# Ordering of the shared x0 PSUM tile between the early top-layer batches and the base tiles on ScalarE

A Trainium2 kernel in raw Bass, reviewed for correctness before it was run.

## The reference

~~~python
import numpy as np
import jax
import jax.numpy as jnp
def _softmax(x, axis=-1):
    return jax.nn.softmax(x, axis=axis)
def _gelu(x):
    return jax.nn.gelu(x, approximate=True)
def _silu(x):
    return jax.nn.silu(x)
def _sigmoid(x):
    return jax.nn.sigmoid(x)
def _layernorm(x, axis=-1, eps=1e-05):
    m = jnp.mean(x, axis=axis, keepdims=True)
    v = jnp.var(x, axis=axis, keepdims=True)
    return (x - m) / jnp.sqrt(v + eps)
def _scatter_add(tgt, idx, src, axis=0):
    return tgt.at[idx].add(src)
def _segment_sum(src, seg, n):
    return jax.ops.segment_sum(src, seg, n)
kernel_name = 'mk_dlrm_tower_d1_rec_r8_58edbe'
def setup_inputs(seed: int=0):
    np.random.seed(seed)
    _w = jnp.asarray
    def _rec_inputs():
        import jax
        import jax.numpy as jnp
        _tk = jax.random.key(seed)
        dense_ctx = jax.random.normal(jax.random.fold_in(_tk, 190), (1024, 16), jnp.float32)
        ids = jnp.stack([jax.random.randint(jax.random.fold_in(_tk, 200 + f), (1024,), 0, v, jnp.int32) for f, v in enumerate([1000, 1000, 1000, 1250, 12500, 125000, 125000, 1250, 1000, 1250, 1250, 125000, 1000, 1000, 12500, 125000, 12500, 125000, 125000, 12500, 1250, 1000, 125000, 1000, 1000, 12500, 1250, 1000, 12500, 1000, 1000, 1000])], axis=1)
        tbl_0 = 0.05 * jax.random.normal(jax.random.fold_in(_tk, 500 + 0), (1000, 16), jnp.float32)
        tbl_1 = 0.05 * jax.random.normal(jax.random.fold_in(_tk, 500 + 1), (1000, 16), jnp.float32)
        tbl_2 = 0.05 * jax.random.normal(jax.random.fold_in(_tk, 500 + 2), (1000, 16), jnp.float32)
        tbl_3 = 0.05 * jax.random.normal(jax.random.fold_in(_tk, 500 + 3), (1250, 16), jnp.float32)
        tbl_4 = 0.05 * jax.random.normal(jax.random.fold_in(_tk, 500 + 4), (12500, 16), jnp.float32)
        tbl_5 = 0.05 * jax.random.normal(jax.random.fold_in(_tk, 500 + 5), (125000, 16), jnp.float32)
        tbl_6 = 0.05 * jax.random.normal(jax.random.fold_in(_tk, 500 + 6), (125000, 16), jnp.float32)
        tbl_7 = 0.05 * jax.random.normal(jax.random.fold_in(_tk, 500 + 7), (1250, 16), jnp.float32)
        tbl_8 = 0.05 * jax.random.normal(jax.random.fold_in(_tk, 500 + 8), (1000, 16), jnp.float32)
        tbl_9 = 0.05 * jax.random.normal(jax.random.fold_in(_tk, 500 + 9), (1250, 16), jnp.float32)
        tbl_10 = 0.05 * jax.random.normal(jax.random.fold_in(_tk, 500 + 10), (1250, 16), jnp.float32)
        tbl_11 = 0.05 * jax.random.normal(jax.random.fold_in(_tk, 500 + 11), (125000, 16), jnp.float32)
        tbl_12 = 0.05 * jax.random.normal(jax.random.fold_in(_tk, 500 + 12), (1000, 16), jnp.float32)
        tbl_13 = 0.05 * jax.random.normal(jax.random.fold_in(_tk, 500 + 13), (1000, 16), jnp.float32)
        tbl_14 = 0.05 * jax.random.normal(jax.random.fold_in(_tk, 500 + 14), (12500, 16), jnp.float32)
        tbl_15 = 0.05 * jax.random.normal(jax.random.fold_in(_tk, 500 + 15), (125000, 16), jnp.float32)
        tbl_16 = 0.05 * jax.random.normal(jax.random.fold_in(_tk, 500 + 16), (12500, 16), jnp.float32)
        tbl_17 = 0.05 * jax.random.normal(jax.random.fold_in(_tk, 500 + 17), (125000, 16), jnp.float32)
        tbl_18 = 0.05 * jax.random.normal(jax.random.fold_in(_tk, 500 + 18), (125000, 16), jnp.float32)
        tbl_19 = 0.05 * jax.random.normal(jax.random.fold_in(_tk, 500 + 19), (12500, 16), jnp.float32)
        tbl_20 = 0.05 * jax.random.normal(jax.random.fold_in(_tk, 500 + 20), (1250, 16), jnp.float32)
        tbl_21 = 0.05 * jax.random.normal(jax.random.fold_in(_tk, 500 + 21), (1000, 16), jnp.float32)
        tbl_22 = 0.05 * jax.random.normal(jax.random.fold_in(_tk, 500 + 22), (125000, 16), jnp.float32)
        tbl_23 = 0.05 * jax.random.normal(jax.random.fold_in(_tk, 500 + 23), (1000, 16), jnp.float32)
        tbl_24 = 0.05 * jax.random.normal(jax.random.fold_in(_tk, 500 + 24), (1000, 16), jnp.float32)
        tbl_25 = 0.05 * jax.random.normal(jax.random.fold_in(_tk, 500 + 25), (12500, 16), jnp.float32)
        tbl_26 = 0.05 * jax.random.normal(jax.random.fold_in(_tk, 500 + 26), (1250, 16), jnp.float32)
        tbl_27 = 0.05 * jax.random.normal(jax.random.fold_in(_tk, 500 + 27), (1000, 16), jnp.float32)
        tbl_28 = 0.05 * jax.random.normal(jax.random.fold_in(_tk, 500 + 28), (12500, 16), jnp.float32)
        tbl_29 = 0.05 * jax.random.normal(jax.random.fold_in(_tk, 500 + 29), (1000, 16), jnp.float32)
        tbl_30 = 0.05 * jax.random.normal(jax.random.fold_in(_tk, 500 + 30), (1000, 16), jnp.float32)
        tbl_31 = 0.05 * jax.random.normal(jax.random.fold_in(_tk, 500 + 31), (1000, 16), jnp.float32)
        _rk = jax.random.fold_in(_tk, 7)
        W_top1 = 0.0693375 * jax.random.normal(jax.random.fold_in(_tk, 801), (208, 512), jnp.float32)
        W_top2 = 0.0441942 * jax.random.normal(jax.random.fold_in(_tk, 802), (512, 256), jnp.float32)
        W_top3 = 0.0625 * jax.random.normal(jax.random.fold_in(_tk, 803), (256, 1), jnp.float32)
        b_top1 = jnp.zeros((512,), jnp.float32)
        b_top2 = jnp.zeros((256,), jnp.float32)
        return (dense_ctx, ids, tbl_0, tbl_1, tbl_2, tbl_3, tbl_4, tbl_5, tbl_6, tbl_7, tbl_8, tbl_9, tbl_10, tbl_11, tbl_12, tbl_13, tbl_14, tbl_15, tbl_16, tbl_17, tbl_18, tbl_19, tbl_20, tbl_21, tbl_22, tbl_23, tbl_24, tbl_25, tbl_26, tbl_27, tbl_28, tbl_29, tbl_30, tbl_31, W_top1, b_top1, W_top2, b_top2, W_top3)
    dense_ctx, ids, tbl_0, tbl_1, tbl_2, tbl_3, tbl_4, tbl_5, tbl_6, tbl_7, tbl_8, tbl_9, tbl_10, tbl_11, tbl_12, tbl_13, tbl_14, tbl_15, tbl_16, tbl_17, tbl_18, tbl_19, tbl_20, tbl_21, tbl_22, tbl_23, tbl_24, tbl_25, tbl_26, tbl_27, tbl_28, tbl_29, tbl_30, tbl_31, W_top1, b_top1, W_top2, b_top2, W_top3 = _rec_inputs()
    def _L0_rec_setup():
        import jax, jax.numpy as jnp
        import numpy as np
        B, M, D = (2048, 32, 16)
        LAYERS = [64, 64, 64]
        key = jax.random.key(seed)
        ks = jax.random.split(key, 4)
        inp = {'embeddings': jax.random.normal(ks[0], (B, M, D), dtype=jnp.float32)}
        hk_1 = M
        for i, hk in enumerate(LAYERS):
            scale = (2.0 / (M * hk_1 + hk)) ** 0.5
            inp[f'W{i}'] = jax.random.normal(ks[i + 1], (M, hk_1, hk), dtype=jnp.float32) * scale
            hk_1 = hk
        return inp
    _L0_rec_all = _L0_rec_setup()
    _L0_rec_in = {k: v for k, v in _L0_rec_all.items() if k in ('W0', 'W1', 'W2')}
    del _L0_rec_all
    return {'dense_ctx': dense_ctx, 'ids': ids, 'tbl_0': tbl_0, 'tbl_1': tbl_1, 'tbl_2': tbl_2, 'tbl_3': tbl_3, 'tbl_4': tbl_4, 'tbl_5': tbl_5, 'tbl_6': tbl_6, 'tbl_7': tbl_7, 'tbl_8': tbl_8, 'tbl_9': tbl_9, 'tbl_10': tbl_10, 'tbl_11': tbl_11, 'tbl_12': tbl_12, 'tbl_13': tbl_13, 'tbl_14': tbl_14, 'tbl_15': tbl_15, 'tbl_16': tbl_16, 'tbl_17': tbl_17, 'tbl_18': tbl_18, 'tbl_19': tbl_19, 'tbl_20': tbl_20, 'tbl_21': tbl_21, 'tbl_22': tbl_22, 'tbl_23': tbl_23, 'tbl_24': tbl_24, 'tbl_25': tbl_25, 'tbl_26': tbl_26, 'tbl_27': tbl_27, 'tbl_28': tbl_28, 'tbl_29': tbl_29, 'tbl_30': tbl_30, 'tbl_31': tbl_31, 'W_top1': W_top1, 'b_top1': b_top1, 'W_top2': W_top2, 'b_top2': b_top2, 'W_top3': W_top3, 'L0_rec_W0': _L0_rec_in['W0'], 'L0_rec_W1': _L0_rec_in['W1'], 'L0_rec_W2': _L0_rec_in['W2']}
def reference(dense_ctx, ids, tbl_0, tbl_1, tbl_2, tbl_3, tbl_4, tbl_5, tbl_6, tbl_7, tbl_8, tbl_9, tbl_10, tbl_11, tbl_12, tbl_13, tbl_14, tbl_15, tbl_16, tbl_17, tbl_18, tbl_19, tbl_20, tbl_21, tbl_22, tbl_23, tbl_24, tbl_25, tbl_26, tbl_27, tbl_28, tbl_29, tbl_30, tbl_31, W_top1, b_top1, W_top2, b_top2, W_top3, L0_rec_W0, L0_rec_W1, L0_rec_W2):
    import jax
    import jax.numpy as jnp
    def _L0_rec_ref(embeddings, W0, W1, W2):
        import jax, jax.numpy as jnp
        import numpy as np
        B, M, D = (2048, 32, 16)
        LAYERS = [64, 64, 64]
        x0 = embeddings
        xk = x0
        outs = []
        for W in (W0, W1, W2):
            xk = jax.nn.relu(jnp.einsum('bmd,bhd,mhk->bkd', x0, xk, W))
            outs.append(jnp.sum(xk, axis=2))
        return jnp.concatenate(outs, axis=1)
    e = jnp.stack([tbl_0[ids[:, 0]], tbl_1[ids[:, 1]], tbl_2[ids[:, 2]], tbl_3[ids[:, 3]], tbl_4[ids[:, 4]], tbl_5[ids[:, 5]], tbl_6[ids[:, 6]], tbl_7[ids[:, 7]], tbl_8[ids[:, 8]], tbl_9[ids[:, 9]], tbl_10[ids[:, 10]], tbl_11[ids[:, 11]], tbl_12[ids[:, 12]], tbl_13[ids[:, 13]], tbl_14[ids[:, 14]], tbl_15[ids[:, 15]], tbl_16[ids[:, 16]], tbl_17[ids[:, 17]], tbl_18[ids[:, 18]], tbl_19[ids[:, 19]], tbl_20[ids[:, 20]], tbl_21[ids[:, 21]], tbl_22[ids[:, 22]], tbl_23[ids[:, 23]], tbl_24[ids[:, 24]], tbl_25[ids[:, 25]], tbl_26[ids[:, 26]], tbl_27[ids[:, 27]], tbl_28[ids[:, 28]], tbl_29[ids[:, 29]], tbl_30[ids[:, 30]], tbl_31[ids[:, 31]]], axis=1)
    z = _L0_rec_ref(e, L0_rec_W0, L0_rec_W1, L0_rec_W2)
    z = z.reshape(z.shape[0], -1)
    h = jnp.concatenate([z, dense_ctx], axis=1)
    h = jnp.maximum(h @ W_top1 + b_top1, 0.0)
    h = jnp.maximum(h @ W_top2 + b_top2, 0.0)
    y = h @ W_top3
    return y
_drawn_inputs = setup_inputs
def setup_inputs(seed=0):
    import zlib
    import numpy as np
    out = dict(_drawn_inputs(seed))
    spreads = {'b_top1': (0.0, 2.0), 'b_top2': (0.0, 0.8)}
    factors = {'tbl_0': 8.0,
     'tbl_1': 8.0,
     'tbl_2': 8.0,
     'tbl_3': 8.0,
     'tbl_4': 8.0,
     'tbl_5': 8.0,
     'tbl_6': 8.0,
     'tbl_7': 8.0,
     'tbl_8': 8.0,
     'tbl_9': 8.0,
     'tbl_10': 8.0,
     'tbl_11': 8.0,
     'tbl_12': 8.0,
     'tbl_13': 8.0,
     'tbl_14': 8.0,
     'tbl_15': 8.0,
     'tbl_16': 8.0,
     'tbl_17': 8.0,
     'tbl_18': 8.0,
     'tbl_19': 8.0,
     'tbl_20': 8.0,
     'tbl_21': 8.0,
     'tbl_22': 8.0,
     'tbl_23': 8.0,
     'tbl_24': 8.0,
     'tbl_25': 8.0,
     'tbl_26': 8.0,
     'tbl_27': 8.0,
     'tbl_28': 8.0,
     'tbl_29': 8.0,
     'tbl_30': 8.0,
     'tbl_31': 8.0,
     'L0_rec_W0': 3.628,
     'L0_rec_W1': 8.0,
     'L0_rec_W2': 8.0,
     'dense_ctx': 7.79}
    for name, (base, spread) in spreads.items():
        noise = np.random.default_rng([zlib.crc32(name.encode()), seed]).standard_normal(out[name].shape)
        drawn = base * np.exp(spread * noise) if base else spread * noise
        out[name] = jnp.asarray(drawn.astype(out[name].dtype))
    for name, factor in factors.items():
        out[name] = (out[name] * factor).astype(out[name].dtype)
    return out
~~~

## The kernel before

This version failed with a data race:

~~~text
RaceCondition: Single-core race (core 0)
WRITE(x0) without proper synchronization with prior op READ(x0) which is Activation instruction #591, but this WRITE is only synchronized with Activation instructions through #590.
Prior Instruction I-2999 : ACT Activation wait:S[h1_soon_mm]>=1 out=[dt.float32@h_1_set:[[3072, 128], [1, 128]]] in=[dt.float32@x0_set:[[1024, 128], [1, 128]], dt.float32@b_1_set:[[4, 128], [1, 1]], 1, 0] func=ActivationFunctionType.Relu 
Current Instruction I-3071 : ACT Activation wait:S[prod_ready]>=96 out=[dt.float32@x0_set:[[1024, 128], [1, 1024]]] in=[dt.float32@first_set:[[1024, 128], [1, 1024]], 0, 1, 0] func=ActivationFunctionType.Copy  update:S[x0_ready]++1
~~~

~~~python
import concourse.bass as bass
from concourse import mybir
from contextlib import ExitStack
B, M, D, K = 1024, 32, 16, 64
P = 128
S = 64
N = S * D
BLK = N // 2
T = M * K // P
G = 4
GROUPS = T // G
J = 8
ROWS = 2 * M + 11
RING = 10
BUFFERS = 6
H1, H2 = 512, 256
HALVES = 2
UNITS = HALVES + (B - HALVES * S // 2) // S
LAST = UNITS - 1
COLS = B // 2
STEP = 4
RUN = P // STEP
BASE_ROW = M - 1
POOL_SLOTS = 3
GATHERS_3 = 4
GATHERS_2 = 7
def half(u):
    return u < HALVES
def width(u):
    return N // 2 if half(u) else N
def fields(u):
    return J if half(u) else 2 * J
def z_at(u):
    return u * S // 4 if half(u) else (u - HALVES // 2) * S // 2
def samples(u):
    return width(u) // (2 * D)
def pool_tiles(layer, u):
    return () if (layer, u) in ((2, 0), (3, 0), (2, 1)) else (5, 6, 7)
def steps_of(layer, u):
    if layer == 1:
        return ((0, 1), (1, 1), (2, 1), (3, 1)) if u == 0 else ((0, 2), (2, 2))
    if not pool_tiles(layer, u):
        return tuple((t, 2) for t in range(0, T, 2))
    return (0, 2), (2, 2), (4, 1), (8, 2), (10, 2), (12, 2), (14, 2)
def order_of(layer, u):
    steps = [("step", i) for i in range(len(steps_of(layer, u)))]
    pool = [("pool", i) for i in range(len(pool_tiles(layer, u)))]
    if not pool:
        return steps
    if layer == 2:
        return steps[:2] + pool[:1] + steps[2:3] + pool[1:2] + steps[3:4] + pool[2:] + steps[4:]
    return steps[:3] + pool[:1] + steps[3:4] + pool[1:2] + steps[4:5] + pool[2:] + steps[5:]
CUT = 3
CUT_ORDER = ([("step", 0), ("step", 1), ("step", 2), ("pool", 0), ("pool", 1), ("pool", 2)],
             [("step", 3), ("step", 4), ("step", 5), ("step", 6)])
def sequence():
    def every(layer, u):
        return [(layer, u, i) for i in range(len(steps_of(layer, u)))]
    yield from every(1, 0)
    for u in range(LAST):
        yield from every(2, u)
        yield from every(1, u + 1)
        if u + 1 < LAST:
            yield from every(3, u)
    yield from every(3, LAST - 1)[:CUT]
    yield from every(2, LAST)
    yield from every(3, LAST - 1)[CUT:]
    yield from every(3, LAST)
def places():
    out, owner, at, made = {}, [0] * RING, 0, 0
    for number, (layer, u, i) in enumerate(sequence()):
        count = steps_of(layer, u)[i][1]
        if at + count > RING:
            at = 0
        out[layer, u, i] = number, at, max(owner[at:at + count]), made + count
        for k in range(count):
            made += 1
            owner[at + k] = made
        at += count
    return out
def pool_places():
    order = [(layer, u) for u in range(LAST - 1) for layer in (2, 3)]
    order += [(2, LAST - 1), (3, LAST - 1), (2, LAST), (3, LAST)]
    tiles = [(layer, u, i) for layer, u in order for i in range(len(pool_tiles(layer, u)))]
    return {tile: k for k, tile in enumerate(tiles)}
def banks():
    order = [(1, 0)]
    for u in range(LAST):
        order += [(2, u), (1, u + 1), (3, u)]
    order += [(2, LAST), (3, LAST)]
    out, had = {}, {}
    for n, stage in enumerate(order):
        bank = out[2, LAST][0] if stage == (3, LAST) else n % 2
        out[stage] = bank, had.get(bank)
        had[bank] = stage
    return out
PLACES, POOL_PLACES, BANKS = places(), pool_places(), banks()
BATCH = COLS // 4
EARLY_PARTS = {5: (0, (0,)), 6: (0, (1,)), 7: (0, (2,)), 8: (0, (3,)), 9: (1, (0,)), 10: (1, (1,)), 11: (1, (2,)),
               12: (1, (3,)), 13: (2, (0,)), 14: (2, (1, 2)), 15: (2, (3,))}
SOON = 3 * BATCH
def batch_units(batch):
    return sum(1 for u in range(UNITS) if z_at(u) < (batch + 1) * BATCH)
def made(layer, u, i=-1):
    return PLACES[layer, u, i % len(steps_of(layer, u))][0] + 1
def made_group(layer, u, g):
    return max(made(layer, u, i) for i, (t, count) in enumerate(steps_of(layer, u)) if t // G == g)
def pool_units(layer, u):
    return sum(1 for v in range(u + 1) if pool_tiles(layer, v))
def used(layer, u):
    return PLACES[layer, u, len(steps_of(layer, u)) - 1][3]
def build(nc, ids0, ids, table, dense_t, w1a, w1b, wsq, w2, w3, wt1, bt1, wt2, bt2, wt3, out):
    fp32, i32 = mybir.dt.float32, mybir.dt.int32
    ALU = mybir.AluOpType
    ACT = mybir.ActivationFunctionType
    with ExitStack() as ctx:
        def sb(name, shape, dt=fp32):
            return ctx.enter_context(nc.sbuf_tensor(name, shape, dt))
        def ps(name, shape):
            return ctx.enter_context(nc.psum_tensor(name, shape, fp32))
        def sem(name):
            return ctx.enter_context(nc.semaphore(name))
        scratch_half = nc.dram_tensor("x0_scratch_half", (HALVES, ROWS, N // 2), fp32, kind="Internal").ap()
        scratch_full = nc.dram_tensor("x0_scratch", (UNITS - HALVES, ROWS, N), fp32, kind="Internal").ap()
        ids0_sb = sb("ids0_sb", [P, 2, J], i32)
        ids_sb = sb("ids_sb", [P, M - 1, J], i32)
        rows = [sb(f"rows{i}", [P, 2 * J * D]) for i in range(2)]
        xt = [sb(f"xt{i}", [P, S * D // 4]) for i in range(2)]
        spread = sb("spread", [P, BUFFERS, G * N])
        first = sb("first", [P, N])
        prod = sb("prod", [P, RING, N])
        prod_pool = sb("prod_pool", [P, POOL_SLOTS, N])
        square = sb("square", [P, N])
        x1_pool = sb("x1_pool", [P, N])
        x2_pool = sb("x2_pool", [P, N])
        relu_out = [sb(f"relu_out{i}", [P, BLK]) for i in range(2)]
        relu_out.append(relu_out[0])
        z = sb("z", [P, 3, COLS])
        w_1 = sb("w_1", [P, G, K])
        w_1b = prod_pool[:, 0, 0:G * K].rearrange("p (t k) -> p t k", k=K)
        w_sq = sb("w_sq", [M, K])
        w_2 = sb("w_2", [P, T, K])
        w_3 = sb("w_3", [P, T, K])
        b_1 = sb("b_1", [P, H1 // P])
        b_2 = sb("b_2", [P, H2 // P])
        w_top3 = sb("w_top3", [P, H2 // P])
        warm = sb("warm", [1, 1])
        w_top1 = sb("w_top1", [P, 3, H1])
        h_1 = sb("h_1", [P, H1 // P, 2, SOON])
        w_dense = [square[64 + M * g:64 + M * g + D, 0:H1] for g in range(2)]
        dense = [square[64 + M * g:64 + M * g + D, H1:H1 + COLS] for g in range(2)]
        free = (GROUPS * LAST + GROUPS) % BUFFERS
        assert free + 2 <= BUFFERS
        old = [spread[:, free:free + 2, :].rearrange("p g n -> p (g n)"),
               prod[:, :, :].rearrange("p t n -> p (t n)")]
        at = [0, 0]
        def room(i, n):
            at[i] += n
            assert at[i] <= (2 * G * N, RING * N)[i]
            return old[i][:, at[i] - n:at[i]]
        w_top2 = room(0, H1 // P * H2).rearrange("p (s n) -> p s n", n=H2)
        h_1_last = room(1, H1 // P * 2 * BATCH).rearrange("p (s g n) -> p s g n", g=2, n=BATCH)
        h_2 = room(1, H2 // P * 2 * BLK).rearrange("p (s g n) -> p s g n", g=2, n=BLK)
        y = room(1, BLK)
        acc = [ps(f"acc{i}", [P, BLK]) for i in range(2)]
        x1 = ps("x1", [P, N])
        x2 = ps("x2", [P, N])
        x0 = ps("x0", [P, N])
        ids0_in, ids_in, consts_in, tower_in = sem("ids0_in"), sem("ids_in"), sem("consts_in"), sem("tower_in")
        w_top2_in = sem("w_top2_in")
        weights_in, small_in = sem("weights_in"), sem("small_in")
        idx_ready, w1_folded = sem("idx_ready"), sem("w1_folded")
        gathered = [sem(f"gathered{i}") for i in range(2)]
        turned = sem("turned")
        scratch_in = [sem(f"scratch_in{i}") for i in range(2)]
        first_in = sem("first_in")
        tile_in = [sem(f"tile_in{t}") for t in range(G)]
        spread_in = [[sem(f"spread_in{i}_{h}") for h in range(2)] for i in range(BUFFERS)]
        x0_ready = sem("x0_ready")
        prod_ready, prod_free = sem("prod_ready"), sem("prod_free")
        pool_ready, pool_free = sem("pool_ready"), sem("pool_free")
        square_ready, square_free = sem("square_ready"), sem("square_free")
        x_ready = [sem(f"x{l + 1}_ready") for l in range(2)]
        x_pool_ready = [sem(f"x{l + 1}_pool_ready") for l in range(2)]
        relu_2_ready = sem("relu_2_ready")
        relu_1_last_ready, relu_last_ready = sem("relu_1_last_ready"), sem("relu_last_ready")
        summed = [sem(f"summed{l}") for l in range(3)]
        h1_soon_mm, h1_soon_out = sem("h1_soon_mm"), sem("h1_soon_out")
        h1_mm, h1_out, h2_mm, h2_out = sem("h1_mm"), sem("h1_out"), sem("h2_mm"), sem("h2_out")
        y_mm, y_out, stored = sem("y_mm"), sem("y_out"), sem("stored")
        def gathers_done(u):
            return 16 * sum(fields(v) for v in range(u % 2, u + 1, 2))
        def stores_done(u):
            return 32 * (u // 2 + 1)
        def tiles(u, t, n):
            q = GROUPS * u + t // G
            assert t % G + n <= G
            w = width(u)
            return spread[:, q % BUFFERS, t % G * w:(t % G + n) * w].rearrange("p (t n) -> p t n", n=w)
        def scratch(u, row, column=0):
            return scratch_half[u, row, column] if half(u) else scratch_full[u - HALVES, row, column]
        def loaded(u, t):
            if u == 0 and t < G:
                return tile_in[t], 16
            q = GROUPS * u + t // G
            return spread_in[q % BUFFERS][t % G // 2], 16 * (q // BUFFERS + (q % BUFFERS > 0))
        def x2_of(u):
            return x0 if u == LAST else x2
        def x2_pool_of(u):
            return x1_pool if u == LAST else x2_pool
        def store(engine, u):
            n = width(u) // 4
            to = scratch(u, 0)
            to = bass.AP(tensor=to.tensor, offset=to.offset, ap=[[n, P], [M * 4 * n, 2], [1, n]])
            src = xt[u % 2][:, 0:n].rearrange("p (a n) -> p a n", a=1)
            engine.dma_start(to, src.to_broadcast([P, 2, n])).then_inc(scratch_in[u % 2], 16)
        def store_wrapped(engine, u):
            n = width(u) // 4
            to = scratch(u, 2 * M)
            to = bass.AP(tensor=to.tensor, offset=to.offset, ap=[[n, 4 * (ROWS - 2 * M)], [1, n]])
            engine.dma_start(to, xt[u % 2][0:4 * (ROWS - 2 * M), 0:n]).then_inc(scratch_in[u % 2], 16)
        def side(x, blk):
            return x.rearrange("p (c g n) -> p g c n", c=4, g=2)[:, blk, :, :]
        def parts(x):
            return x.rearrange("p (c n) -> p c n", c=4)
        def to_h1(t, g):
            return x0[:, g * BLK:g * BLK + BATCH]
        def to_h1_last(t, g):
            return x2[:, g * BLK + t * BATCH:g * BLK + (t + 1) * BATCH]
        def to_h2(t, g):
            return (x1, x0)[g][:, t * BLK:(t + 1) * BLK]
        def to_y(g):
            return acc[g][M * g:M * g + 1, :]
        block = ctx.enter_context(nc.Block())
        @block.sync
        def _(sp):
            def load_first(u):
                sp.wait_ge(scratch_in[u % 2], stores_done(u))
                if u:
                    sp.wait_ge(x0_ready, u)
                n = width(u)
                src = scratch(u, BASE_ROW)
                src = bass.AP(tensor=src.tensor, offset=src.offset, ap=[[n, RUN], [4 * n, STEP], [1, n]])
                sp.dma_start(first[:, 0:n], src).then_inc(first_in, 16)
            def load(u, t, count, landed):
                src, n = scratch(u, t), width(u)
                src = bass.AP(tensor=src.tensor, offset=src.offset, ap=[[n, RUN], [8 * n, STEP], [1, count * n]])
                sp.dma_start(tiles(u, t, count).rearrange("p t n -> p (t n)"), src).then_inc(landed, 16)
            def load_group(u, g):
                sp.wait_ge(scratch_in[u % 2], stores_done(u))
                for t in (G * g, G * g + 2):
                    load(u, t, 2, loaded(u, t)[0])
            sp.dma_start(ids0_sb[:, :, :], ids0).then_inc(ids0_in, 16)
            sp.dma_start(ids_sb[:, :, :], ids).then_inc(ids_in, 16)
            sp.wait_ge(turned, 1)
            store(sp, 0)
            load_first(0)
            for t in range(G):
                load(0, t, 1, tile_in[t])
            sp.wait_ge(tile_in[1], 16)
            for g in range(1, GROUPS):
                load_group(0, g)
            load_first(1)
            for u in range(LAST):
                if u >= 1:
                    sp.wait_ge(prod_ready, made_group(3, u - 1, 2))
                load_group(u + 1, 0)
                if u < HALVES:
                    sp.wait_ge(*loaded(u + 1, 2))
                if u >= 1:
                    sp.wait_ge(prod_ready, made_group(3, u - 1, 3))
                load_group(u + 1, 1)
                sp.wait_ge(prod_ready, made_group(3, u, 0))
                sp.wait_ge(square_ready, u + 1)
                load_group(u + 1, 2)
                if 0 < u and u + 2 < UNITS:
                    load_first(u + 2)
                sp.wait_ge(prod_ready, made_group(3, u, 1))
                if pool_tiles(3, u):
                    sp.wait_ge(pool_ready, POOL_PLACES[3, u, 2] + 1)
                load_group(u + 1, 3)
                if u == 0:
                    load_first(2)
            sp.wait_ge(prod_ready, made(3, LAST - 1))
            sp.dma_start(w_top2[:, :, :], wt2.rearrange("(s p) n -> p s n", p=P)).then_inc(w_top2_in, 16)
            for g in range(2):
                sp.wait_ge(y_out, g + 1)
                sp.dma_start(out[g:g + 1, :], y[M * g:M * g + 1, :]).then_inc(stored, 16)
            sp.wait_ge(stored, 32)
        @block.gpsimd
        def _(pool):
            def gather(u, part):
                if u >= UNITS:
                    return
                if part.start == 0 and u >= 2:
                    pool.wait_ge(turned, u - 1)
                for j in range(fields(u))[part]:
                    group = u if half(u) else HALVES + 2 * (u - HALVES) + j // J
                    index = ids_sb[:, group - 1, j % J:j % J + 1] if group else ids0_sb[:, 0, j:j + 1]
                    nc.gpsimd.indirect_dma_start(
                        rows[u % 2][:, j * D:(j + 1) * D], None, table,
                        bass.IndirectOffsetOnAxis(ap=index, axis=0)).then_inc(gathered[u % 2], 16)
            def products(u, layer):
                x = x1_pool if layer == 2 else x2_pool_of(u)
                if pool_tiles(layer, u):
                    pool.wait_ge(x_pool_ready[layer - 2], pool_units(layer, u))
                for i, t in enumerate(pool_tiles(layer, u)):
                    k = POOL_PLACES[layer, u, i]
                    pool.wait_ge(*loaded(u, t))
                    if k >= POOL_SLOTS:
                        pool.wait_ge(pool_free, k - POOL_SLOTS + 1)
                    nc.gpsimd.tensor_tensor(prod_pool[:, k % POOL_SLOTS, 0:width(u)], tiles(u, t, 1)[:, 0, :],
                                            x[:, 0:width(u)], ALU.mult).then_inc(pool_ready, 1)
            pool.wait_ge(idx_ready, 1)
            gather(0, slice(0, fields(0)))
            pool.wait_ge(idx_ready, 2)
            gather(1, slice(0, fields(1)))
            gather(2, slice(0, GATHERS_2))
            for u in range(LAST - 1):
                products(u, 2)
                gather(u + 2, slice(GATHERS_2, None))
                gather(u + 3, slice(0, GATHERS_3))
                products(u, 3)
                gather(u + 3, slice(GATHERS_3, GATHERS_2))
            products(LAST - 1, 2)
            products(LAST - 1, 3)
            products(LAST, 2)
            products(LAST, 3)
        @block.vector
        def _(dve):
            def turn(u):
                dve.wait_ge(gathered[u % 2], gathers_done(u))
                if u >= 2:
                    dve.wait_ge(scratch_in[u % 2], stores_done(u - 2))
                n = fields(u) * D
                nc.vector.transpose(xt[u % 2][:, 0:n].rearrange("p (g b e) -> p g e b", b=32, e=D // 4),
                                    rows[u % 2][:, 0:n].rearrange("p (g q e) -> p g e q", q=32, e=D // 4)).then_inc(turned, 1)
            def multiply(layer, u, i, x):
                t, count = steps_of(layer, u)[i]
                _, at, free, _ = PLACES[layer, u, i]
                if layer < 3:
                    dve.wait_ge(*loaded(u, t))
                if free:
                    dve.wait_ge(prod_free, free)
                n = width(u)
                nc.vector.tensor_tensor(
                    prod[:, at:at + count, 0:n], tiles(u, t, count),
                    x[:, 0:n].rearrange("p (a n) -> p a n", a=1).to_broadcast([P, count, n]),
                    ALU.mult).then_inc(prod_ready, 1)
            def layer_1(u):
                dve.wait_ge(x0_ready, u + 1)
                for i in range(len(steps_of(1, u))):
                    multiply(1, u, i, x0)
            dve.wait_ge(ids0_in, 16)
            nc.vector.tensor_tensor(ids0_sb[:, 0, :], ids0_sb[:, 0, :], ids0_sb[:, 1, :], ALU.add).then_inc(idx_ready, 1)
            dve.wait_ge(ids_in, 16)
            nc.vector.tensor_tensor(ids_sb[:, :, :], ids_sb[:, :, :], ids0_sb[:, 1:2, :].to_broadcast([P, M - 1, J]),
                                    ALU.add).then_inc(idx_ready, 1)
            dve.wait_ge(consts_in, 48)
            nc.vector.tensor_tensor(w_1[:, :, :], w_1[:, :, :], w_1b[:, :, :], ALU.add).then_inc(w1_folded, 1)
            turn(0)
            layer_1(0)
            for u in range(LAST):
                dve.wait_ge(x_ready[0], u + 1)
                for i in range(len(steps_of(2, u))):
                    if i == 1 and u == 0:
                        turn(1)
                    multiply(2, u, i, x1)
                layer_1(u + 1)
                if 0 < u and u + 2 < UNITS:
                    turn(u + 2)
                dve.wait_ge(x_ready[1], u + 1)
                if u + 1 < LAST:
                    for i in range(len(steps_of(3, u))):
                        if i == 4 and u == 0:
                            turn(2)
                        multiply(3, u, i, x2)
            for i in range(CUT):
                multiply(3, LAST - 1, i, x2)
            dve.wait_ge(x_ready[0], LAST + 1)
            for i in range(len(steps_of(2, LAST))):
                multiply(2, LAST, i, x1)
            for i in range(CUT, len(steps_of(3, LAST - 1))):
                multiply(3, LAST - 1, i, x2)
            dve.wait_ge(x_ready[1], LAST + 1)
            for i in range(len(steps_of(3, LAST))):
                multiply(3, LAST, i, x2_of(LAST))
            dve.wait_ge(relu_last_ready, 1)
            nc.vector.tensor_reduce(z[:, 2, z_at(LAST):COLS],
                                    relu_out[2][:, :].rearrange("p (c b e) -> p b c e", c=4, e=D // 4),
                                    axis=mybir.AxisListType.XY, op=ALU.add).then_inc(summed[2], 1)
        @block.scalar
        def _(act):
            def spread_out(u, to, src):
                n = width(u) // 2
                for blk in range(2):
                    for copy in range(2):
                        last = nc.scalar.activation(side(to[K * copy:K * copy + K, 0:2 * n], blk),
                                                    parts(src[K * blk:K * blk + K, 0:n]), ACT.Relu)
                return last
            def buffer_free(u, layer):
                if layer == 0 and u > 1:
                    act.wait_ge(summed[2], u - 1)
                if layer == 2:
                    act.wait_ge(summed[0], min(u + 2, UNITS))
            def sum_kept(u, layer, src):
                buffer_free(u, layer)
                if u:
                    act.wait_ge(summed[layer], u)
                n = width(u) // 2
                per_b = src[:, 0:n].rearrange("p (c b e) -> p b c e", c=4, e=D // 4)
                to = relu_out[layer][:, 0:n].rearrange("p (b c e) -> p b c e", c=4, e=D // 4)
                for b in range(samples(u)):
                    last = nc.scalar.activation(to[:, b, :, :], per_b[:, b, :, :], ACT.Relu,
                                                accum_out=z[:, layer, z_at(u) + b:z_at(u) + b + 1])
                last.then_inc(summed[layer], 1)
            def sum_from(u, layer):
                kept = relu_out[layer][:, 0:width(u) // 2].rearrange("p (c b e) -> p b c e", c=4, e=D // 4)
                for b in range(samples(u)):
                    last = nc.scalar.activation(kept[:, b, :, :], kept[:, b, :, :], ACT.Copy,
                                                accum_out=z[:, layer, z_at(u) + b:z_at(u) + b + 1])
                last.then_inc(summed[layer], 1)
            def sum_2(u):
                act.wait_ge(relu_2_ready, u + 1)
                sum_from(u, 1)
            def early_h1(u):
                batch, parts_of = EARLY_PARTS.get(u, (0, ()))
                for t in parts_of:
                    n = sum(len(EARLY_PARTS[v][1]) for v in EARLY_PARTS if v < u) + parts_of.index(t) + 1
                    act.wait_ge(h1_soon_mm, n)
                    for g in range(2):
                        last = nc.scalar.activation(h_1[:, t, g, batch * BATCH:(batch + 1) * BATCH], to_h1(t, g), ACT.Relu,
                                                    bias=b_1[:, t:t + 1])
                    last.then_inc(h1_soon_out, 1)
            def base_tile(u):
                act.wait_ge(first_in, 16 * (u + 1))
                if u:
                    act.wait_ge(prod_ready, made(1, u - 1))
                nc.scalar.activation(x0[:, 0:width(u)], first[:, 0:width(u)], ACT.Copy).then_inc(x0_ready, 1)
            def squares(u):
                act.wait_ge(*loaded(u, 0))
                if u:
                    act.wait_ge(square_free, u)
                nc.scalar.activation(square[0:M, 0:width(u)], tiles(u, 0, 1)[0:M, 0, :],
                                     ACT.Square).then_inc(square_ready, 1)
            def stores(u):
                act.wait_ge(turned, u + 1)
                store(act, u)
                store_wrapped(act, u)
            def after_1(u):
                src = acc[BANKS[1, u][0]]
                act.wait_ge(square_free, u + 1)
                spread_out(u, x1, src).then_inc(x_ready[0], 1)
                if u < 2:
                    stores(u + 1)
                if pool_tiles(2, u):
                    spread_out(u, x1_pool, src).then_inc(x_pool_ready[0], 1)
                if u < LAST:
                    sum_kept(u, 0, src)
                else:
                    buffer_free(u, 0)
                    act.wait_ge(summed[0], LAST)
                    nc.scalar.activation(relu_out[0][:, :], src[:, :], ACT.Relu).then_inc(relu_1_last_ready, 1)
            def after_2(u):
                src = acc[BANKS[2, u][0]]
                act.wait_ge(prod_free, used(2, u))
                spread_out(u, x2_of(u), src).then_inc(x_ready[1], 1)
                if u == 0:
                    squares(1)
                if pool_tiles(3, u):
                    spread_out(u, x2_pool_of(u), src).then_inc(x_pool_ready[1], 1)
                if u:
                    act.wait_ge(summed[1], u)
                n = width(u) // 2
                nc.scalar.activation(relu_out[1][:, 0:n], src[:, 0:n], ACT.Relu).then_inc(relu_2_ready, 1)
                if 0 < u and u + 2 < UNITS:
                    stores(u + 2)
            def after_3(u):
                act.wait_ge(prod_free, used(3, u))
                src = acc[BANKS[3, u][0]]
                if u < LAST:
                    sum_kept(u, 2, src)
                else:
                    buffer_free(u, 2)
                    act.wait_ge(summed[2], LAST)
                    nc.scalar.activation(relu_out[2][:, :], src[:, :], ACT.Relu).then_inc(relu_last_ready, 1)
            act.dma_start(w_1[:, :, :], w1a).then_inc(consts_in, 16)
            act.dma_start(w_1b[:, :, :], w1b).then_inc(consts_in, 16)
            act.dma_start(w_sq[:, :], wsq).then_inc(consts_in, 16)
            act.dma_start(w_2[:, :, :], w2).then_inc(weights_in, 16)
            act.dma_start(w_3[:, :, :], w3).then_inc(weights_in, 16)
            act.dma_start(b_1[:, :], bt1.rearrange("(t p) -> p t", p=P), allow_slow_non_contiguous=True).then_inc(small_in, 16)
            act.dma_start(b_2[:, :], bt2.rearrange("(t p) -> p t", p=P), allow_slow_non_contiguous=True).then_inc(small_in, 16)
            act.dma_start(w_top3[:, :], wt3.rearrange("(t p) o -> p (t o)", p=P), allow_slow_non_contiguous=True).then_inc(small_in, 16)
            for g in range(2):
                act.dma_start(w_top1[64 * g:64 * g + K, :, :], wt1[0:3 * K, :].rearrange("(l k) n -> k l n", k=K)).then_inc(tower_in, 16)
                act.dma_start(w_dense[g], wt1[3 * K:3 * K + D, :]).then_inc(tower_in, 16)
                act.dma_start(dense[g], dense_t[g]).then_inc(tower_in, 16)
            act.wait_ge(consts_in, 48)
            nc.scalar.activation(warm[:, :], w_sq[0:1, 0:1], ACT.Relu)
            act.wait_ge(small_in, 48)
            act.wait_ge(turned, 1)
            store_wrapped(act, 0)
            base_tile(0)
            squares(0)
            after_1(0)
            for u in range(LAST):
                base_tile(u + 1)
                if u:
                    squares(u + 1)
                after_2(u)
                after_1(u + 1)
                early_h1(u)
                sum_2(u)
                if u + 1 < LAST:
                    after_3(u)
            act.wait_ge(relu_1_last_ready, 1)
            sum_from(LAST, 0)
            after_2(LAST)
            after_3(LAST - 1)
            sum_2(LAST)
            after_3(LAST)
            for t in range(H1 // P):
                for g in range(2):
                    act.wait_ge(h1_mm, 2 * t + g + 1)
                    nc.scalar.activation(h_1_last[:, t, g, :], to_h1_last(t, g), ACT.Relu, bias=b_1[:, t:t + 1]).then_inc(h1_out, 1)
            for g in range(2):
                for t in range(H2 // P):
                    act.wait_ge(h2_mm, 2 * g + t + 1)
                    nc.scalar.activation(h_2[:, t, g, :], to_h2(t, g), ACT.Relu, bias=b_2[:, t:t + 1]).then_inc(h2_out, 1)
            for g in range(2):
                act.wait_ge(y_mm, g + 1)
                nc.scalar.activation(y[M * g:M * g + 1, :], to_y(g), ACT.Copy).then_inc(y_out, 1)
        @block.tensor
        def _(pe):
            def contract(u, to, w, moving, start, stop):
                n = width(u) // 2
                for blk in range(2):
                    last = nc.tensor.matmul(parts(to[K * blk:K * blk + K, 0:n]), w, side(moving[:, 0:2 * n], blk),
                                            start=start, stop=stop)
                return last
            def bank_of(layer, u):
                bank, before = BANKS[layer, u]
                if before == (1, LAST):
                    pe.wait_ge(relu_1_last_ready, 1)
                elif before:
                    pe.wait_ge((summed[0], relu_2_ready, summed[2])[before[0] - 1], before[1] + 1)
                return acc[bank]
            def layer_1(u):
                to = bank_of(1, u)
                for i, (t, count) in enumerate(steps_of(1, u)):
                    pe.wait_ge(prod_ready, made(1, u, i))
                    at = PLACES[1, u, i][1]
                    for k in range(count):
                        contract(u, to, w_1[:, t + k, :], prod[:, at + k, :], t + k == 0, False).then_inc(prod_free, 1)
                pe.wait_ge(square_ready, u + 1)
                contract(u, to, w_sq[:, :], square[0:M, :], False, True).then_inc(square_free, 1)
            def layer(u, number, order, done=0):
                w = (w_2, w_3)[number - 2]
                to = acc[BANKS[number, u][0]] if done else bank_of(number, u)
                for kind, i in order:
                    if kind == "pool":
                        k = POOL_PLACES[number, u, i]
                        pe.wait_ge(pool_ready, k + 1)
                        contract(u, to, w[:, pool_tiles(number, u)[i], :], prod_pool[:, k % POOL_SLOTS, :], False,
                                 False).then_inc(pool_free, 1)
                        done += 1
                    else:
                        pe.wait_ge(prod_ready, made(number, u, i))
                        t, count = steps_of(number, u)[i]
                        at = PLACES[number, u, i][1]
                        for k in range(count):
                            done += 1
                            contract(u, to, w[:, t + k, :], prod[:, at + k, :], done == 1,
                                     done == T).then_inc(prod_free, 1)
                return done
            def sums_in(to, t, l, columns):
                for g in range(2):
                    own = slice(64 * g, 64 * g + K)
                    last = nc.tensor.matmul(to(t, g), w_top1[own, l, t * P:(t + 1) * P], z[own, l, columns],
                                            start=l == 0, stop=l == 2)
                return last
            def dense_in(to, t, columns):
                for g in range(2):
                    nc.tensor.matmul(to(t, g), w_dense[g][:, t * P:(t + 1) * P], dense[g][:, columns], start=False, stop=False)
            def early_h1(u):
                batch, parts_of = EARLY_PARTS.get(u, (0, ()))
                columns = slice(batch * BATCH, (batch + 1) * BATCH)
                for t in parts_of:
                    n = sum(len(EARLY_PARTS[v][1]) for v in EARLY_PARTS if v < u) + parts_of.index(t)
                    if n:
                        pe.wait_ge(h1_soon_out, n)
                    else:
                        pe.wait_ge(tower_in, 96)
                    for l in range(2):
                        pe.wait_ge(summed[l], batch_units(batch))
                        sums_in(to_h1, t, l, columns)
                    dense_in(to_h1, t, columns)
                    pe.wait_ge(summed[2], batch_units(batch))
                    sums_in(to_h1, t, 2, columns).then_inc(h1_soon_mm, 1)
            pe.wait_ge(consts_in, 48)
            pe.wait_ge(w1_folded, 1)
            layer_1(0)
            pe.wait_ge(weights_in, 32)
            for u in range(LAST):
                layer(u, 2, order_of(2, u))
                layer_1(u + 1)
                early_h1(u)
                if u + 1 < LAST:
                    layer(u, 3, order_of(3, u))
            done = layer(LAST - 1, 3, CUT_ORDER[0])
            layer(LAST, 2, order_of(2, LAST))
            layer(LAST - 1, 3, CUT_ORDER[1], done)
            layer(LAST, 3, order_of(3, LAST))
            def to_layer_2(g, t, columns, h, done):
                for s in range(H1 // P):
                    if done:
                        pe.wait_ge(h1_out, 2 * s + g + 1)
                    last = nc.tensor.matmul(to_h2(t, g)[:, columns], w_top2[:, s, t * P:(t + 1) * P], h[:, s, g, :],
                                            start=s == 0, stop=s == H1 // P - 1)
                if done:
                    last.then_inc(h2_mm, 1)
            soon, late = slice(0, SOON), slice(SOON, COLS)
            pe.wait_ge(h1_soon_out, 3 * (H1 // P))
            pe.wait_ge(w_top2_in, 16)
            for t in range(H2 // P):
                to_layer_2(0, t, soon, h_1, False)
            for t in range(H1 // P):
                for l in range(2):
                    pe.wait_ge(summed[l], UNITS)
                    sums_in(to_h1_last, t, l, late)
                dense_in(to_h1_last, t, late)
                pe.wait_ge(summed[2], UNITS)
                for g in range(2):
                    own = slice(64 * g, 64 * g + K)
                    nc.tensor.matmul(to_h1_last(t, g), w_top1[own, 2, t * P:(t + 1) * P], z[own, 2, late],
                                     start=False, stop=True).then_inc(h1_mm, 1)
            for t in range(H2 // P):
                to_layer_2(1, t, soon, h_1, False)
            for g in range(2):
                for t in range(H2 // P):
                    to_layer_2(g, t, late, h_1_last, True)
            pe.wait_ge(small_in, 48)
            for s in range(H2 // P):
                for g in range(2):
                    pe.wait_ge(h2_out, 2 * g + s + 1)
                    last = nc.tensor.matmul(to_y(g), w_top3[:, s:s + 1], h_2[:, s, g, :],
                                            start=s == 0, stop=s == H2 // P - 1)
                    if s == H2 // P - 1:
                        last.then_inc(y_mm, 1)
def kernel(**inputs):
    import numpy as np
    import concourse.bacc as bacc
    from concourse.bass_utils import run_bass_kernel_spmd
    nc = bacc.Bacc("TRN2", target_bir_lowering=False, num_devices=1)
    arrays = {}
    def give(name, a):
        arrays[name] = np.ascontiguousarray(a)
        return nc.dram_tensor(name, arrays[name].shape, mybir.dt.from_np(arrays[name].dtype),
                              kind="ExternalInput").ap()
    tables = [np.asarray(inputs[f"tbl_{i}"]) for i in range(M)]
    starts = np.cumsum([0] + [len(t) for t in tables[:-1]]).astype(np.int32)
    ids = np.asarray(inputs["ids"])
    turns = ids.reshape(M, S // 2, 4, J).transpose(2, 1, 0, 3).reshape(P, M, J)
    offsets = np.repeat(starts.reshape(4, 1, J), S // 2, axis=1).reshape(P, 1, J)
    dense = np.asarray(inputs["dense_ctx"]).T
    halves = dense[:, 0:S].reshape(D, HALVES, 2, S // 4).transpose(2, 0, 1, 3).reshape(2, D, S // 2)
    rest = dense[:, S:].reshape(D, -1, 2, S // 2).transpose(2, 0, 1, 3).reshape(2, D, COLS - S // 2)
    dense_t = np.concatenate([halves, rest], axis=2)
    w0, w1, w2 = (np.asarray(inputs[f"L0_rec_W{i}"]) for i in range(3))
    p = np.arange(P)
    i, r = p // STEP, p % STEP
    field = (i[:, None] + 8 * r[:, None] + np.arange(T)) % M
    other = ((i + 4 * r - 1) % M)[:, None] + np.zeros(G, np.int64)
    mine = field[:, 0:G]
    twice = (mine - other) % M == M // 2
    w1b = w0[other, mine]
    w1b[twice] = 0.0
    args = [give("ids0", np.concatenate([turns[:, 0:1], offsets], axis=1)),
            give("ids_rest", turns[:, 1:]),
            give("table", np.concatenate(tables)), give("dense_t", dense_t),
            give("w1a", w0[mine, other]), give("w1b", w1b), give("wsq", w0[field[0:M, 0], field[0:M, 0]]),
            give("w2", w1[field, (p % K)[:, None]]), give("w3", w2[field, (p % K)[:, None]]),
            give("wt1", inputs["W_top1"]), give("bt1", inputs["b_top1"]),
            give("wt2", inputs["W_top2"]), give("bt2", inputs["b_top2"]),
            give("wt3", inputs["W_top3"])]
    out = nc.dram_tensor("y_out_dram", (2, COLS), mybir.dt.float32, kind="ExternalOutput").ap()
    build(nc, *args, out)
    r = run_bass_kernel_spmd(nc, [arrays], core_ids=[0])
    y = np.asarray(r.results[0]["y_out_dram"])
    halves = y[:, 0:S // 2].reshape(2, HALVES, S // 4).transpose(1, 0, 2)
    rest = y[:, S // 2:].reshape(2, -1, S // 2).transpose(1, 0, 2)
    return np.concatenate([halves.reshape(S, 1), rest.reshape(B - S, 1)])
~~~

## The change

The early slices of the first top layer are accumulated in `x0` between two uses of that tile as the spread base field, and ScalarE reads them out into `h_1`. The change makes ScalarE wait for its own read-outs, counted by `h1_soon_out`, before it writes `x0` again. A helper `early_h1_kept(u)` counts the parts of all trips before `u`. It is called in `base_tile` and, for the last unit, in `after_2`, where `x0` stands in for `x2`.

~~~diff
--- before.py
+++ after.py
@@ -431,10 +431,15 @@
                     for g in range(2):
                         last = nc.scalar.activation(h_1[:, t, g, batch * BATCH:(batch + 1) * BATCH], to_h1(t, g), ACT.Relu,
                                                     bias=b_1[:, t:t + 1])
                     last.then_inc(h1_soon_out, 1)
+            def early_h1_kept(u):
+                n = sum(len(EARLY_PARTS[v][1]) for v in EARLY_PARTS if v < u)
+                if n:
+                    act.wait_ge(h1_soon_out, n)
             def base_tile(u):
                 act.wait_ge(first_in, 16 * (u + 1))
+                early_h1_kept(u - 1)
                 if u:
                     act.wait_ge(prod_ready, made(1, u - 1))
                 nc.scalar.activation(x0[:, 0:width(u)], first[:, 0:width(u)], ACT.Copy).then_inc(x0_ready, 1)
             def squares(u):
@@ -463,8 +468,10 @@
                     nc.scalar.activation(relu_out[0][:, :], src[:, :], ACT.Relu).then_inc(relu_1_last_ready, 1)
             def after_2(u):
                 src = acc[BANKS[2, u][0]]
                 act.wait_ge(prod_free, used(2, u))
+                if u == LAST:
+                    early_h1_kept(u)
                 spread_out(u, x2_of(u), src).then_inc(x_ready[1], 1)
                 if u == 0:
                     squares(1)
                 if pool_tiles(3, u):
~~~

## The check

The check is the build for the chip, then a run in the instruction-level simulator with its race detector on. The run must end, and the outputs must be finite and agree with the reference within bounds. The ways it can end:

A. it passes
B. a data race: two accesses to the same memory (SBUF, PSUM or DRAM) that nothing orders, a PSUM bank conflict among them
C. a semaphore race: a wait that different increments can meet, or an increment or clear that is not ordered with a wait and can change what the wait sees
D. deadlock or hang: instructions wait on each other for ever, whether the build finds the cycle, the simulator stops, or the run times out
E. NaN or inf turns up in an output or on the way
F. wrong values: finite, but they differ from the reference by more than the check allows
G. a read of memory that was never written or still holds another tile's data, or an access out of bounds
H. the build refuses the kernel: no space, an operand or instruction that the hardware rules do not allow, or a check of the builder such as low-precision accumulation
I. the chip stops the program with an error

## The review, before the run

`UNITS` is 17 and `LAST` is 16. `EARLY_PARTS` holds 12 parts, in trips 5 to 15.

**`x0`, ScalarE read then ScalarE write.** This was the reported race. `early_h1(u)` runs in trip u, and the next writer is `base_tile(u + 2)` in trip u+1. That call makes `early_h1_kept(u + 1)`, which sums parts with `v < u + 1` and so includes trip u. `base_tile(7)` waits for 1, and `base_tile(16)` waits for 11. `last.then_inc(h1_soon_out, 1)` sits on the g=1 activation, so in-order completion covers the g=0 read that was reported. Only ScalarE increments this semaphore, and all n increments come earlier in its own program, so no deadlock arises. For u=0 the sum is 0 and no wait is emitted.

**`x0` in `after_2(LAST)`.** The wait is 12 and covers `early_h1(15)`. Vector's reads for `layer_1(16)` and the write of `base_tile(16)` are ordered through `act.wait_ge(prod_free, used(2, u))`. No other ScalarE write to `x0` follows a read-out.

**`x0`, TensorE writes.** `early_h1(u)` follows `layer_1(u + 1)`, whose `prod_ready` waits show that Vector has finished with `x0`. Each later part waits `h1_soon_out` for the part before it, including the two parts of trip 14. In the tail, `to_h2` for g=1 writes `x0` after layer 3 of unit 16 has waited on its products.

**`summed` counts.** `batch_units` is 5, 9, 13 for the early batches. At trips 5, 9, 13 `summed[1]` and `summed[2]` have reached 5, 9, 13 and `summed[0]` is ahead. The final waits of 17 are met: 16+1 for layer 0, 17 for layer 1, 16 plus Vector's reduce for layer 2. That last increment is ordered by `relu_last_ready`.

**Reused SBUF.**
- `w_top2` lands in spread buffer 2, which last held group 62 (unit 15, tiles 8–11). It waits `made(3, LAST - 1)`, and no Pool product reads those tiles.
- `h_1_last`, `h_2` and `y` sit in ring slots 0 to 3, written only after TensorE has passed all products.
- `x1_pool` is rewritten for unit 16 after `used(2, 16)`, whose last contraction follows the Pool contractions.
- The shared `relu_out[0]` is ordered by `buffer_free`.

**Tail order.** The cut of layer 3 for unit 15 is the same in `sequence`, Vector and TensorE. Group 3 of unit 16 waits for step 2 of (3, 15), inside the cut of 3, and for Pool products that precede it. Banks: (3,15) uses 0; (2,16) and (3,16) use 1, guarded by `relu_1_last_ready` and `relu_2_ready`.

**Numerics and layout.** `h_1` columns 0:384 and `h_1_last` columns 384:512 match `soon` and `late`. Dense columns use the same unit order as `z_at`. A `start` on the late columns of a bank clears written-bits, not finished data, and the `to_h1_last` groups follow one another in each bank, so no open sum is lost.

**Least trusted place.** `to_h1_last` packs four t slices into one `x2` bank per g. TensorE starts slice t+1 without waiting on `h1_out`, while ScalarE may still read slice t from the same bank. The bytes are disjoint, so an element-wise detector has nothing to report. The Trainium skill's "PSUM — Partial Sum Buffer" page says such an overlap in one bank and quadrant collides on silicon, disjoint columns included. A bank-wide check would report it here. The earlier run shows that unsynchronised same-engine writes to disjoint columns of one bank (`spread_out`) are accepted, which points to element tracking but does not settle the cross-engine case.

**Build.** No new buffers, operands or shapes are introduced. The earlier version already built and ran past trip 5.

Chances: A 0.66, B 0.22, C 0.01, D 0.03, E 0.01, F 0.04, G 0.01, H 0.01, I 0.01

Forecast: A

## The result

The version failed with a data race.

~~~text
PsumBankConflict: PSUM bank conflict (core 0): Activation READ(x2) and the earlier PE WRITE(x2) both use PSUM bank 4, partitions 0-31, and nothing orders them: the earlier instruction is PE instruction #1381 and engine Activation is only synchronized with PE instructions through #1369. Two engines may not access one 2048-byte PSUM bank within the same 32-partition quadrant at the same time, reads included and whether or not their bytes overlap (here partitions 0-127 on PE and 0-127 on Activation): the bank is one single-ported RAM per partition and the hardware does not arbitrate. On trn2 the NEFF runs to completion and NRT reports TRAINIUM_NC_ERROR_TYPE_PSUM_COLLISION (NRT_EXEC_COMPLETED_WITH_ERR, code 1004), a colliding read can return corrupted data and a colliding Activation or DVE write is mostly dropped; measured for every pairing of a PE write, an Activation read or write and a DVE read or write in one block, clean across quadrants and across banks. Order the two with a semaphore wait, or put them on different banks. (neuron-cc's scheduler fences such pairs, in a pass concourse does not run; Tile serializes the accesses to each PSUM bank.)
Prior Instruction I-6377 :  PE Matmult wait:S[summed1]>=17 out=[dt.float32@x2_set+256:[[1024, 128], [1, 128]]] in=[dt.float32@z_set+896:[[1536, 64], [1, 128]], dt.float32@w_top1_set+768:[[1536, 64], [1, 128]]] start_tensor_calc=False stop_tensor_calc=False tile_size=(64, 128) tile_position=(0, 0) 
Current Instruction I-4471 : ACT Activation wait:S[h1_mm]>=1 out=[dt.float32@prod_set:[[10240, 128], [1, 128]]] in=[dt.float32@x2_set:[[1024, 128], [1, 128]], dt.float32@b_1_set:[[4, 128], [1, 1]], 1, 0] func=ActivationFunctionType.Relu  update:S[h1_out]++1
~~~

## The repair

A later version passed the same check. Against the failing version:

~~~diff
--- before.py
+++ after.py
@@ -527,9 +527,9 @@
             after_3(LAST - 1)
             sum_2(LAST)
             after_3(LAST)
-            for t in range(H1 // P):
-                for g in range(2):
-                    act.wait_ge(h1_mm, 2 * t + g + 1)
+            for g in range(2):
+                act.wait_ge(h1_mm, 2 * (H1 // P - 1) + g + 1)
+                for t in range(H1 // P):
                     nc.scalar.activation(h_1_last[:, t, g, :], to_h1_last(t, g), ACT.Relu, bias=b_1[:, t:t + 1]).then_inc(h1_out, 1)
             for g in range(2):
                 for t in range(H2 // P):
@@ -622,7 +622,7 @@
             def to_layer_2(g, t, columns, h, done):
                 for s in range(H1 // P):
                     if done:
-                        pe.wait_ge(h1_out, 2 * s + g + 1)
+                        pe.wait_ge(h1_out, g * (H1 // P) + s + 1)
                     last = nc.tensor.matmul(to_h2(t, g)[:, columns], w_top2[:, s, t * P:(t + 1) * P], h[:, s, g, :],
                                             start=s == 0, stop=s == H1 // P - 1)
                 if done:
~~~

## Which parts matter

Each of these was run through the same check:

- only the part of the repair at lines 530 to 532 (from `for t in range(H1 // P):`) of the failing version: passed the check
- only the part of the repair at lines 625 to 625 (from `pe.wait_ge(h1_out, 2 * s + g + 1)`) of the failing version: failed with a data race, as before

## Why

The fault lies in the tail, in how the last batch of the first top layer is read out of `x2`. `x2` is `[P, N]` in fp32, 1024 columns or two 2 KiB banks. `to_h1_last(t, g)` returns `x2[:, g * BLK + t * BATCH:g * BLK + (t + 1) * BATCH]`. All four slices t of one g therefore share one bank. Counting `acc` (banks 0 and 1) and `x1` (2 and 3), the g=0 half of `x2` is bank 4, the bank in the message.

TensorE runs `for t in range(H1 // P):` with eight matmuls per trip: l=0 for both g, l=1 for both g, dense for both g, then l=2 for g=0 and g=1. Only the last two carry `.then_inc(h1_mm, 1)`. No line in this loop waits on `h1_out`. The `summed` waits ask for `UNITS` and are already met in trip 0. So after raising `h1_mm` to 1, TensorE issues the g=1 matmul of trip 0 and goes straight on to slices 1, 2 and 3 of the same bank.

ScalarE ran t outside and g inside, waiting `act.wait_ge(h1_mm, 2 * t + g + 1)`. Its first read waits for 1 and takes columns 0:128, which is the `x2_set` operand at offset 0. That orders it after the g=0, l=2 matmul of trip 0 and nothing later.

The prior instruction writes `x2_set+256`, with `w_top1_set+768` (1·512 + 2·128) and `z_set+896` (1·512 + 384). That is t=2, l=1, g=0. Within the loop, the incrementing matmul has index 6 and this one 16 + 2 = 18. The difference of 12 matches #1369 and #1381. The bytes are disjoint, but the bank and quadrants are the same, so two engines use one bank with no order. By the same count every read with t below 3 was exposed, in both banks.

The change itself did not cause this. The tail stood in the version before, whose run stopped earlier, at the `x0` race. That race is no longer what the tool reports.

In the repair, lines 530 to 532 decide; run alone, they passed. ScalarE now takes g outside and waits `2 * (H1 // P - 1) + g + 1`, which is 7 for g=0 and 8 for g=1. The counts are raised in the order (t, g), so 7 marks the last TensorE write to bank 4 and 8 the last to bank 5. TensorE writes `x2` no more after that, since `to_h2` uses `x1` and `x0`, and `to_y` uses `acc`. This is a real ordering and a cure. The price is that the read-outs no longer overlap the sums of the same bank; no timing is shown.

Line 625 is not needed for safety. With the new read-out order, slice (s, g) is finished at count 4g + s + 1. The old waits `2 * s + g + 1` give 1, 3, 5, 7 for g=0, at or above the needed 1, 2, 3, 4. For g=1 they give 2, 4, 6, 8 against 5, 6, 7, 8, but TensorE has already waited for 7 in g=0. The new expression matches the waits to the new order; the first wait for g=0 is 1 either way, but its later slices wait for 2, 3 and 4 in place of 3, 5 and 7. Run alone it failed as before, because ScalarE's loop was unchanged. By arithmetic that combination also has a second fault: for g=0, s=1 it waits for 2, while the old order writes that slice third. Whether the tool would report this was not run.

## On a chip

Yes, very probably: the "PSUM — Partial Sum Buffer" skill page reports that a TensorE write and a ScalarE read in one bank and quadrant raise `PSUM_COLLISION`, disjoint columns included, with status 1004, and that colliding readers mostly get wrong data, fewer elements of it for smaller footprints. By the code, TensorE has nothing left to wait for in this loop after the first `h1_mm` increment, so the two streams are likely to overlap. No run on a chip is shown.

## The review in hindsight

The review named the cause and chose another letter. Its "Least trusted place" paragraph describes the pair the tool reported: TensorE starting slice t+1 without waiting on `h1_out` while ScalarE reads slice t from one `x2` bank. It also cited the rule that disjoint columns still collide, and gave case B 0.22.

The step that went wrong is the weight put on "The bytes are disjoint, so an element-wise detector has nothing to report." That holds for a detector that works by element, which the review had not shown and itself said was not settled across engines. The support offered was that "unsynchronised same-engine writes to disjoint columns of one bank (`spread_out`) are accepted". Those accesses are all ScalarE's, and the bank rule concerns two different engines, so they say nothing about it. The earlier run ended at the `x0` race, so its silence about the tail was no evidence either.

The code settled the ordering before any run. `act.wait_ge(h1_mm, 2 * t + g + 1)` with t=0, g=0 is a wait for 1, and no `h1_out` wait stands in TensorE's loop. With a documented collision rule, an unordered pair and a case B that lists "a PSUM bank conflict among them", the forecast should have gone to B. The review's account of the `x0` waits is borne out in so far as that race is no longer reported.

## What to carry to other kernels

Order PSUM accesses by different engines per bank and quadrant, not per column. When several column slices of one 2 KiB bank are filled in turn on the same partitions, a semaphore per slice does not protect a reader while the writer goes on to the next slice. Check that the reader waits for the writer's last write to that bank and that the next writer of the bank waits for the reader, or see whether the slices can stand in different banks, each with its own ordering. When a fix clears the first race reported, check the code past the point where the earlier run stopped, since that run says nothing about it.
